# A change to a kernel

A Trainium2 kernel in raw Bass. Each change is traced through the code before it is run; then its result is given, and at the end why.

## The inputs

From the reference program:

~~~python
kernel_name = 'mk_prb_d1_jaxref_r8_603534'
_drawn_inputs = setup_inputs
def setup_inputs(seed: int=0):
    np.random.seed(seed)
    _w = jnp.asarray
    def _L0_attn_setup():
        import jax, jax.numpy as jnp
        import numpy as np
        N_HEAD = 16
        MIN_CTX = 32
        FULL_CTX = 128
        def _pruning_ratio(T):
            if T < MIN_CTX:
                return 1.0
            if T >= FULL_CTX:
                return 0.2
            progress = (T - MIN_CTX) / (FULL_CTX - MIN_CTX)
            return 0.5 - 0.3 * progress
        key = jax.random.key(seed)
        ks = jax.random.split(key, 3)
        B, T, C = (2, 256, 128)
        x = jax.random.normal(ks[0], (B, T, C), jnp.float32)
        w_attn = jax.random.normal(ks[1], (3 * C, C), jnp.float32) * 0.02
        b_attn = jnp.zeros((3 * C,), jnp.float32)
        w_proj = jax.random.normal(ks[2], (C, C), jnp.float32) * 0.02
        b_proj = jnp.zeros((C,), jnp.float32)
        return {'x': x, 'w_attn': w_attn, 'b_attn': b_attn, 'w_proj': w_proj, 'b_proj': b_proj}
    _L0_attn_in = _L0_attn_setup()
    def _L0_ffn_setup():
        import jax, jax.numpy as jnp
        import numpy as np
        B, S, D_MODEL, D_FF, E, R, TOP_K = (4, 256, 128, 512, 8, 16, 2)
        key = jax.random.key(seed)
        ks = jax.random.split(key, 9)
        sd = 1.0 / np.sqrt(D_MODEL)
        return {'hidden_states': jax.random.normal(ks[0], (B, S, D_MODEL), jnp.float32), 'wi': jax.random.normal(ks[1], (D_FF, D_MODEL), jnp.float32) * sd, 'bi': jax.random.normal(ks[2], (D_FF,), jnp.float32) * 0.01, 'wo': jax.random.normal(ks[3], (D_MODEL, D_FF), jnp.float32) * (1.0 / np.sqrt(D_FF)), 'bo': jax.random.normal(ks[4], (D_MODEL,), jnp.float32) * 0.01, 'lora_A': jax.random.normal(ks[5], (E, R, D_MODEL), jnp.float32) * sd, 'lora_B': jax.random.normal(ks[6], (E, D_FF, R), jnp.float32) * 0.02, 'gate_w': jax.random.normal(ks[7], (E, D_MODEL), jnp.float32) * sd, 'gate_b': jax.random.normal(ks[8], (E,), jnp.float32) * 0.01}
    _L0_ffn_in = _L0_ffn_setup()
    _d = {'L0_attn_x': _L0_attn_in['x'], 'L0_attn_w_attn': _L0_attn_in['w_attn'], 'L0_attn_b_attn': _L0_attn_in['b_attn'], 'L0_attn_w_proj': _L0_attn_in['w_proj'], 'L0_attn_b_proj': _L0_attn_in['b_proj'], 'L0_ffn_wi': _L0_ffn_in['wi'], 'L0_ffn_bi': _L0_ffn_in['bi'], 'L0_ffn_wo': _L0_ffn_in['wo'], 'L0_ffn_bo': _L0_ffn_in['bo'], 'L0_ffn_lora_A': _L0_ffn_in['lora_A'], 'L0_ffn_lora_B': _L0_ffn_in['lora_B'], 'L0_ffn_gate_w': _L0_ffn_in['gate_w'], 'L0_ffn_gate_b': _L0_ffn_in['gate_b']}
    _x0 = _d['L0_attn_x']
    _d['L0_attn_x'] = jax.random.normal(jax.random.fold_in(jax.random.key(seed), 1), (8, 512, 128), dtype=_x0.dtype)
    del _x0
    return _d
def setup_inputs(seed=0):
    import zlib
    import numpy as np
    out = dict(_drawn_inputs(seed))
    spreads = {'L0_attn_b_attn': (0.0, 0.531), 'L0_attn_b_proj': (0.0, 0.1)}
    factors = {'L0_attn_w_attn': 8.0,
     'L0_attn_w_proj': 3.586,
     'L0_ffn_bi': 8.0,
     'L0_ffn_bo': 6.371,
     'L0_ffn_gate_b': 23.412}
    for name, (base, spread) in spreads.items():
        noise = np.random.default_rng([zlib.crc32(name.encode()), seed]).standard_normal(out[name].shape)
        drawn = base * np.exp(spread * noise) if base else spread * noise
        out[name] = jnp.asarray(drawn.astype(out[name].dtype))
    for name, factor in factors.items():
        out[name] = (out[name] * factor).astype(out[name].dtype)
    return out
~~~

## The kernel

This version passes the check below. Parts that the changes do not touch are left out, as marked.

~~~python
from contextlib import ExitStack
import concourse.bass as bass
from concourse import mybir
F32 = mybir.dt.float32
BF16 = mybir.dt.bfloat16
ALU = mybir.AluOpType
ACT = mybir.ActivationFunctionType
AX = mybir.AxisListType.X
P = 128
B, T, C = 8, 512, 128
STEPS = 4
NH, HD = 16, 8
NA = T // P
FF, NE, R = 512, 8, 16
NF = FF // P
KEEP = max(1, int(T * 0.2)) - 1
SCALE = 1.0 / HD ** 0.5
EPS = 1e-5
BIG = 1.0e30
MARK = -3.0e38
FAST = 2
SLACK = 8 * FAST
HALVINGS = 8
REACH = 1.25
AIM = KEEP - SLACK / 2 + 0.5
PADS = SLACK
ROUNDS = -(-KEEP // 8)
WIDE = PADS + T
VW = HD + 1
Q_PART = (0, 0, 1, 1, 0, 2)
K_PART = (0, 1, 0, 1, 2, 0)
STACK = 8 * len(Q_PART)
ROWS = 96
UNITS = [(a, h, 4 // w) for a, w in ((0, 1), (1, 2), (2, 4), (3, 4)) for h in range(0, NH, 4 // w)]
NU = len(UNITS)
LAST = [max(u for u in range(NU) if UNITS[u][0] == a) for a in range(NA)]
HEADS_TO = [sum(x[2] for x in UNITS[:u + 1]) for u in range(NU)]
OFF = [P * a * (a + 1) // 2 for a in range(NA + 1)]
FOFF = [sum(T - P * x for x in range(c)) for c in range(NA + 1)]
NS_RING, NT_RING, NM_RING = 3, 2, 2
NA_RING, NP_RING = 6, 4
LAG_T, LAG_P = 3, 6
TAIL = 12
HIDDEN_AT = (14, 17, 20, 23)
FFN_JOBS = [("z", 1, "act"), ("mask0", 3, "dve"), ("mask1", 4, "dve")] + \
    [(f"h{f}{j}", HIDDEN_AT[f] + j, "act") for f in range(NF) for j in range(2)] + \
    [("down", 27, "dve")]
ATT_JOBS = [(f"yt{a}", LAST[a] + LAG_P + 2, "act") for a in range(NA)] + \
    [("proj0", 39, "dve"), ("proj1", LAST[3] + LAG_P + 4, "dve")]
PREP_AT = {
    "moments": (0, -14), "root": (0, -13), "xt": (2, -10), "q": (3, -8), "k": (4, -6),
    "rest_q": (4, -7), "second_q": (5, -6), "third_q": (6, -5),
    "rest_k": (5, -5), "second_k": (6, -4), "third_k": (7, -3),
    "gate": (8, -2), "route": (8, -1), "choices": (9, 0), "share": (10, 1),
    "s0": (11, 5), "s1": (12, 6), "s2": (13, 7), "s3": (14, 8), "v": (15, 9),
    "scan0": (12, 6), "scan1": (13, 7), "scan2": (14, 8), "scan3": (15, 9),
    "f0": (16, 10), "f1": (17, 11), "f2": (18, 12), "f3": (19, 13),
    "search": (20, 14),
    "under_narrow": (36, 30), "under_wide": (36, 31), "reach": (37, 31),
    "marks_narrow": (38, 32), "marks_wide": (38, 33),
    "top0_narrow": (39, 33), "top0_wide": (39, 34), "replace0_narrow": (39, 35), "replace0_wide": (39, 36),
    "top1_narrow": (40, 36), "top1_wide": (40, 37), "replace1_narrow": (40, 38), "replace1_wide": (40, 39),
    "flag": (41, 40),
    "mask_0": (42, 41), "mask_1": (42, 42), "mask_2": (43, 43), "mask_3": (44, 44),
}
PREP_JOBS = [("xt", "act"), ("q", "act"), ("k", "act"), ("gate", "dve"), ("v", "dve")] + \
    [(f"s{c}", "act") for c in range(NA)] + [(f"f{a}", "dve") for a in range(NA)] + [("flag", "dve")]
def at(name, n):
    return PREP_AT[name][min(n, 1)] + NU * n
SETUP_JOBS = ["w_attn", "w_in", "w_out", "lora_b", "small", "rows"]
class Plan:
    def __init__(self, steps, preps, setup):
        jobs = [(-1, (name, 0), "act") for name in SETUP_JOBS] if setup else []
        for k in range(steps):
            jobs += [(NU * k + o, (name, k), who) for name, o, who in FFN_JOBS + ATT_JOBS]
        for n in range(preps):
            jobs += [(at(name, n), (name, n), who) for name, who in PREP_JOBS]
        jobs.sort(key=lambda x: x[0])
        self.at, self.number, self.place, self.reads, self.last = {}, {}, {}, {}, []
        counts = {"act": 0, "dve": 0}
        for i, (t, key, who) in enumerate(jobs):
            self.at.setdefault(t, []).append(key)
            self.number[key] = i
            if key[0][0] == "h" and key[0][2] == "1":
                self.place[key] = self.place[key[0][:2] + "0", key[1]]
                self.last[self.place[key]] = key
            else:
                self.place[key] = len(self.last)
                self.last.append(key)
            counts[who] += 1
            self.reads[key] = (who, counts[who])
def build(nc, x, w_attn, b_attn, w_proj, b_proj, wi, bi, wo, bo, lora_a, lora_b, gate_w, gate_b, out):
    ctx = ExitStack()
    with ctx:
        def sb(name, shape, dt=F32):
            return ctx.enter_context(nc.sbuf_tensor(name, shape, dt))
        def sem(name):
            return ctx.enter_context(nc.semaphore(name))
# ... lines 99 to 116 left out
        raw_bqk = sb("raw_bqk", [2, P])
        bqk_dh = sb("bqk_dh", [2, P])
        bias_row = sb("bias_row", [1, P + NE])
        bp_row = sb("bp_row", [1, C])
        bo_row = sb("bo_row", [1, C])
        bo2_row = sb("bo2_row", [1, C])
        wq = sb("wq", [C, P])
        wk = sb("wk", [C, P])
        wv = sb("wv", [C, P])
        wi_t = sb("wi_t", [C, FF])
        wo_t = sb("wo_t", [P, NF, C])
        b_t = sb("b_t", [NE * R, FF])
        a_t = sb("a_t", [C, NE * R])
        wp_t = sb("wp_t", [P, C])
        gate_t = sb("gate_t", [C, NE])
        bi_col = sb("bi_col", [P, NF])
        bqk_col = sb("bqk_col", [P, 2])
        bias_b = sb("bias_b", [P, P + NE])
        xs = sb("xs", [P, 2, NA, C])
        stats = sb("stats", [P, NA, 6])
        mv = sb("mv", [P, NA, 2])
        var = sb("var", [P, NA])
        rstd = sb("rstd", [P, NA])
        xn = sb("xn", [P, NA, C])
        xnt = sb("xnt", [C, 2, T])
        qk32 = sb("qk32", [P, 2, T])
        parts = sb("parts", [P, 2, 3, T], BF16)
        qs = sb("qs", [ROWS, 2, NH, T], BF16)
        ks = sb("ks", [ROWS, 2, NH, T], BF16)
        va = sb("va", [P, 2, NA, NH * VW])
        s0 = sb("s0", [P, FOFF[NA]])
        ft = sb("ft", [P, FOFF[NA]])
        nf = sb("nf", [P, OFF[NA]])
        work = sb("work", [P, NA, WIDE])
        junk = sb("junk", [P, 2, T], BF16)
        greatest = sb("greatest", [P, NA])
        halves = sb("halves", [P, HALVINGS, NA])
# ... lines 154 to 182 left out
        hsum = sb("hsum", [P, NF, T])
        down = sb("down", [P, NA, C])
        mx = sb("mx", [P, NA_RING, 4])
        pr = sb("pr", [P, NP_RING, T])
# ... lines 187 to 190 left out
        def bank(name):
            return ctx.enter_context(nc.psum_tensor(name, [P, 512], F32))
# ... lines 193 to 195 left out
        ps_m = [bank(f"ps_m{i}") for i in range(NM_RING)]
        names = ["w_in", "x_in", "const", "w_prep", "scored", "masked", "shifted", "turned", "weighed",
                 "summed", "normed", "m_full", "act_read", "dve_read", "varred", "rooted", "xn_done",
                 "limited", "ruled", "split", "stacked", "less_done", "exp_done", "hot_done", "hot_wide", "scanned", "nf_done", "halved", "counted", "rested", "parted", "again",
                 "selected", "mask_done", "h_sum", "stored", "dve_chain", "pool_chain",
                 "act_chain", "sel", "zeroed"]
        s = {n: sem(n) for n in names}
        w_in, x_in, const, w_prep = s["w_in"], s["x_in"], s["const"], s["w_prep"]
        scored, masked, shifted, turned = s["scored"], s["masked"], s["shifted"], s["turned"]
        weighed, summed, normed = s["weighed"], s["summed"], s["normed"]
        m_full, act_read, dve_read = s["m_full"], s["act_read"], s["dve_read"]
        varred, rooted, xn_done, split, stacked = s["varred"], s["rooted"], s["xn_done"], s["split"], s["stacked"]
        less_done, exp_done, hot_done, hot_wide = s["less_done"], s["exp_done"], s["hot_done"], s["hot_wide"]
        scanned, nf_done, selected, mask_done = s["scanned"], s["nf_done"], s["selected"], s["mask_done"]
        h_sum, stored = s["h_sum"], s["stored"]
        dve_chain, pool_chain, act_chain, sel = s["dve_chain"], s["pool_chain"], s["act_chain"], s["sel"]
        zeroed, halved, counted, rested, parted = s["zeroed"], s["halved"], s["counted"], s["rested"], s["parted"]
        again, limited, ruled = s["again"], s["limited"], s["ruled"]
        x_d = x.rearrange("b (a p) c -> b p a c", p=P)
        out_d = out.rearrange("b (a p) c -> b p a c", p=P)
        def run_block(i, steps, preps, setup=False):
            plan = Plan(steps, preps, setup)
            into = (lambda n: 0) if setup else (lambda n: (n + 1) % 2)
            end = NU * max(steps, preps) + TAIL
            def full(name, k):
                return plan.number[name, k] + 1
            def wait_full(eng, name, k):
                eng.wait_ge(m_full, full(name, k))
            def wait_read(eng, name, k):
                who, n = plan.reads[name, k]
                eng.wait_ge(act_read if who == "act" else dve_read, n)
            def m_bank(name, k):
                return ps_m[plan.place[name, k] % NM_RING]
            with nc.Block() as block:
                def store(sp, k, part):
                    wait_read(sp, ("proj0", "proj1")[part], k)
                    lo, hi = ((0, NA - 1), (NA - 1, NA))[part]
                    b = i * STEPS + k
                    sp.dma_start(out_d[bass.ds(b, 1), :, lo:hi, :].rearrange("o p a c -> p (o a) c"),
                                 res[:, lo:hi, :]).then_inc(stored, 16)
                @block.sync
                def _(sp):
                    if setup:
                        sp.dma_start(xs[:, 0, :, :], x_d[0]).then_inc(x_in, 16)
                        sp.dma_start(raw_attn, w_attn.rearrange("(t p) c -> p t c", p=P)).then_inc(w_in, 16)
                        sp.dma_start(raw_wi, wi.rearrange("(f p) c -> p f c", p=P)).then_inc(w_in, 16)
                        sp.dma_start(raw_wo, wo).then_inc(w_in, 16)
                        for f in range(NF):
                            sp.dma_start(raw_b[:, f], lora_b[:, P * f:P * f + P, :].rearrange("e p r -> p e r"))\
                                .then_inc(w_in, 16)
                        sp.dma_start(raw_a, lora_a.rearrange("e r c -> (e r) c")).then_inc(w_in, 16)
                        sp.dma_start(raw_wp, w_proj).then_inc(w_in, 16)
                        sp.dma_start(raw_gate[:, :], gate_w).then_inc(w_in, 16)
                        sp.dma_start(raw_bi[:, :], bi.rearrange("(f p) -> f p", p=P)).then_inc(w_in, 16)
                        sp.dma_start(raw_bqk[:, :], b_attn[0:2 * P].rearrange("(t p) -> t p", p=P)).then_inc(w_in, 16)
                        sp.dma_start(bias_row[:, 0:P], b_attn[2 * P:3 * P].rearrange("(o p) -> o p", o=1))\
                            .then_inc(w_in, 16)
                        sp.dma_start(bias_row[:, P:P + NE], gate_b.rearrange("(o p) -> o p", o=1)).then_inc(w_in, 16)
                        sp.dma_start(bp_row[:, :], b_proj.rearrange("(o p) -> o p", o=1)).then_inc(w_in, 16)
                        sp.dma_start(bo_row[:, :], bo.rearrange("(o p) -> o p", o=1)).then_inc(w_in, 16)
                    def fetch(n):
                        if n >= 1:
                            wait_read(sp, "down", n - 1)
                        b = i * STEPS + (1 + n)
                        if n == STEPS - 1:
                            b = (B - STEPS) - i * (B - STEPS)
                        sp.dma_start(xs[:, into(n), :, :],
                                     x_d[bass.ds(b, 1)].rearrange("o p a c -> p (o a) c")).then_inc(x_in, 16)
                    if not setup:
                        fetch(0)
                    for k in range(max(steps, preps)):
                        if k < preps:
                            for t in range(2):
                                if t == 0 and k >= 1:
                                    sp.wait_ge(scored, NU * k)
                                if setup:
                                    sp.wait_ge(zeroed, 2)
                                sp.wait_ge(split, 2 * k + t + 1)
                                stack, part = ((qs, Q_PART), (ks, K_PART))[t]
                                for j in range(len(part)):
                                    sp.dma_start(stack[8 * j:8 * j + 8, into(k), :, :], parts[:, t, part[j], :])\
                                        .then_inc(stacked, 16)
                        if k >= 1 and steps:
                            store(sp, k - 1, 1)
                        if not setup and k + 1 < preps:
                            fetch(k + 1)
                        if k < steps:
                            store(sp, k, 0)
                    if steps:
                        store(sp, steps - 1, 1)
                        sp.wait_ge(stored, 32 * steps)
                    sp.wait_ge(stacked, 192 * preps)
                @block.gpsimd
                def _(pool):
                    chain = [0]
                    def link(ins):
                        chain[0] += 1
                        ins.then_inc(pool_chain, 1)
                        pool.wait_ge(pool_chain, chain[0])
                    if setup:
                        link(nc.gpsimd.memset(ident[:, :], 0.0))
                        nc.gpsimd.affine_select(out=ident[:, :], in_=ident[:, :], compare_op=ALU.not_equal, fill=1.0,
                                                base=0, pattern=[[-1, P]], channel_multiplier=1).then_inc(const, 1)
                        link(nc.gpsimd.memset(minus_half[:, :], -0.5))
                        link(nc.gpsimd.memset(half_mark[:, :], -MARK / 2))
                        link(nc.gpsimd.memset(not_first[:, :], 1.0))
                        link(nc.gpsimd.affine_select(out=not_first[:, 0:1], in_=not_first[:, 0:1],
                                                     compare_op=ALU.is_gt, fill=0.0, base=0, pattern=[[0, 1]],
                                                     channel_multiplier=1))
                        link(nc.gpsimd.memset(ident16[:, :], 0.0))
                        link(nc.gpsimd.affine_select(out=ident16[:, :], in_=ident16[:, :], compare_op=ALU.not_equal,
                                                     fill=1.0, base=0, pattern=[[-1, P]], channel_multiplier=1))
                        link(nc.gpsimd.memset(causal[:, :], 0.0))
                        link(nc.gpsimd.affine_select(out=causal[:, :], in_=causal[:, :], compare_op=ALU.is_ge,
                                                     fill=-BIG, base=0, pattern=[[-1, P]], channel_multiplier=1))
                        link(nc.gpsimd.iota(query[:, :], pattern=[[P, NA]], base=1, channel_multiplier=1,
                                            allow_small_or_imprecise_dtypes=True))
                        link(nc.gpsimd.iota(pad_no[:, :, :], pattern=[[0, NA], [1, PADS]], base=0, channel_multiplier=0,
                                            allow_small_or_imprecise_dtypes=True))
                        nc.gpsimd.memset(va[:, :, :, :], 1.0).then_inc(const, 1)
                    def pool_prepares(n, t):
                        if t == at("root", n):
                            pool.wait_ge(varred, n + 1)
                            if setup:
                                pool.wait_ge(pool_chain, chain[0])
                            nc.gpsimd.tensor_tensor(rstd[:, :], var[:, :], minus_half[:, :], ALU.pow).then_inc(rooted, 1)
                            pool.wait_ge(rooted, n + 1)
                            if n >= 1:
                                wait_full(pool, "xt", n - 1)
                            for a in range(NA):
                                nc.gpsimd.tensor_scalar(xn[:, a, :], xs[:, into(n), a, :], mv[:, a, 0:1],
                                                        rstd[:, a:a + 1], ALU.subtract, ALU.mult).then_inc(xn_done, 1)
                        for j in range(2):
                            if t == at(("rest_q", "rest_k")[j], n):
                                wait_read(pool, ("q", "k")[j], n)
                                nc.gpsimd.tensor_tensor(rest[:, j, :], qk32[:, j, :], parts[:, j, 0, :], ALU.subtract)\
                                    .then_inc(rested, 1)
                            if t == at(("third_q", "third_k")[j], n):
                                pool.wait_ge(parted, 2 * n + j + 1)
                                nc.gpsimd.tensor_tensor(parts[:, j, 2, :], rest[:, j, :], parts[:, j, 1, :],
                                                        ALU.subtract).then_inc(split, 1)
                        for a in range(NA):
                            if t == at(f"s{a}", n):
                                wait_read(pool, f"s{a}", n)
                                edge = s0[:, FOFF[a]:FOFF[a] + P]
                                nc.gpsimd.affine_select(out=edge, in_=edge, compare_op=ALU.is_gt, fill=0.0, base=0,
                                                        pattern=[[1, P]], channel_multiplier=-1).then_inc(ruled, 1)
                            if t == at(f"f{a}", n):
                                wait_read(pool, f"f{a}", n)
                                edge = nf[:, OFF[a] + P * a:OFF[a + 1]]
                                nc.gpsimd.tensor_tensor(edge, edge, causal[:, :], ALU.add).then_inc(nf_done, 1)
                            if t != at(f"mask_{a}", n):
                                continue
                            pool.wait_ge(limited, NA * n + a + 1)
                            edge = work[:, a, PADS + P * a:PADS + P * a + P]
                            link(nc.gpsimd.affine_select(out=edge, in_=edge, compare_op=ALU.not_equal, fill=0.0,
                                                         base=0, pattern=[[-1, P]], channel_multiplier=1))
                            if not setup:
                                pool.wait_ge(masked, NH * NA * n)
                            nc.gpsimd.tensor_tensor(mask[:, into(n), OFF[a]:OFF[a + 1]], nf[:, OFF[a]:OFF[a + 1]],
                                                    work[:, a, PADS:PADS + P * (a + 1)], ALU.subtract)\
                                .then_inc(mask_done, 1)
                    for t in range(end):
                        k, o = divmod(t, NU)
                        if k < steps:
                            a, h0, g = UNITS[o]
                            w = P * (a + 1)
                            for j in range(g):
                                col = ar[:, t % NA_RING, w * j:w * j + w]
                                pool.wait_ge(masked, NH * NA * k + HEADS_TO[o] - g + j + 1)
                                nc.gpsimd.tensor_scalar(col, col, -1.0, mx[:, t % NA_RING, j:j + 1], ALU.mult, ALU.add)\
                                    .then_inc(shifted, 1)
                        for n in range(preps):
                            pool_prepares(n, t)
                        if k < steps:
                            for f in range(NF):
                                if o == dict((n, q) for n, q, _ in FFN_JOBS)[f"h{f}1"] + 1:
                                    wait_read(pool, f"h{f}1", k)
                                    if f == 0 and k >= 1:
                                        wait_full(pool, "down", k - 1)
                                    nc.gpsimd.tensor_tensor(hsum[:, f, :], h[:, 2 * (f % 2), :], h[:, 2 * (f % 2) + 1, :],
                                                            ALU.add).then_inc(h_sum, 1)
                @block.scalar
                def _(act):
                    chain = [0]
                    def link(ins):
                        chain[0] += 1
                        ins.then_inc(act_chain, 1)
                    def copy(dst, src, name, k, last=True, **kw):
                        ins = nc.scalar.activation(dst, src, ACT.Identity, **kw)
                        ins.then_inc(act_read if last else act_chain, 1)
                    if setup:
                        wait_full(act, "w_attn", 0)
# ... lines 389 to 440 left out
                    for t in range(end):
                        k, o = divmod(t, NU)
                        for name, n in plan.at.get(t, []):
# ... lines 444 to 462 left out
                            elif name[0] == "s":
# ... lines 464 to 469 left out
                                nc.scalar.activation(s0[:, FOFF[j]:FOFF[j] + w], m[:, 0:w], ACT.Relu,
                                                     scale=not_first[:, min(j, 1):min(j, 1) + 1]).then_inc(act_read, 1)
                            elif name == "z":
                                if n >= 1:
# ... lines 474 to 498 left out
                def _(pe):
                    def fill(name, n):
# ... lines 501 to 533 left out
                        elif name in ("q", "k"):
                            wait_read(pe, "xt", n)
                            last = nc.tensor.matmul(m[:, :], (wq if name == "q" else wk)[:, :], xnt[:, c, :],
                                                    start=True, stop=True)
# ... lines 538 to 611 left out
                    def turn(u):
                        k, o = divmod(u, NU)
                        a, h0, g = UNITS[o]
                        pe.wait_ge(shifted, NH * NA * k + HEADS_TO[o])
                        if u >= NT_RING:
                            pe.wait_ge(weighed, u - NT_RING + 1)
                        for j in range(g * (a + 1)):
                            last = nc.tensor.transpose(ps_t[u % NT_RING][:, P * j:P * j + P],
                                                       ar[:, u % NA_RING, P * j:P * j + P], ident[:, :])
                        last.then_inc(turned, 1)
                    def weigh(u):
# ... lines 623 to 633 left out
                        last.then_inc(summed, 1)
                    if setup:
                        for name in SETUP_JOBS:
                            fill(name, 0)
# ... lines 638 to 647 left out
                def _(dve):
                    chain = [0]
                    def link(ins):
                        chain[0] += 1
                        ins.then_inc(dve_chain, 1)
                        dve.wait_ge(dve_chain, chain[0])
                    if setup:
                        for stack in (qs, ks):
                            nc.vector.memset(stack[:, 0].rearrange("p h t -> p (h t)").bitcast(F32), 0.0)\
# ... lines 657 to 661 left out
                        nc.vector.tensor_copy(bqk_dh[:, :].rearrange("t (d h) -> t d h", d=HD),
                                              raw_bqk[:, :].rearrange("t (h d) -> t d h", d=HD)).then_inc(w_prep, 1)
                        nc.vector.tensor_scalar(bo2_row[:, :], bo_row[:, :], 2.0, None, ALU.mult).then_inc(w_prep, 1)
                    def constants():
                        for stack in (qs, ks):
                            nc.vector.memset(stack[:, 1].rearrange("p h t -> p (h t)").bitcast(F32), 0.0)\
                                .then_inc(zeroed, 1)
                        dve.wait_ge(const, 2)
                        link(nc.vector.reciprocal(reach[:, :], query[:, :]))
                        link(nc.vector.tensor_scalar(reach[:, :], reach[:, :], REACH * KEEP, 1.0, ALU.mult, ALU.min))
                        link(nc.vector.tensor_scalar(all_low[:, :], query[:, :], KEEP + 0.5, None, ALU.is_lt))
                        for a in range(NA):
                            w = P * (a + 1)
                            link(nc.vector.memset(few[:, a:a + 1], float(w - AIM if a < 2 else w - 2 * AIM)))
                    def moments(n):
                        c = into(n)
                        dve.wait_ge(x_in, 16 * (n + 1))
                        for a in range(NA):
                            last = nc.vector.bn_stats(stats[:, a, :], xs[:, c, a, :])
                            last.then_inc(dve_chain, 1)
                            chain[0] += 1
                        dve.wait_ge(dve_chain, chain[0])
                        for a in range(NA):
                            nc.vector.bn_aggr(mv[:, a, :], stats[:, a, :]).then_inc(dve_chain, 1)
                            chain[0] += 1
                        dve.wait_ge(dve_chain, chain[0])
                        nc.vector.tensor_scalar(var[:, :], mv[:, :, 1], EPS, None, ALU.add).then_inc(varred, 1)
                    def wide(col):
                        return col.rearrange("p (a o) -> p a o", o=1).to_broadcast([P, NA, NE])
                    def choose(j):
                        link(nc.vector.tensor_reduce(best[:, j, :], logit[:, :, :], AX, ALU.max))
                        link(nc.vector.tensor_tensor(eq[:, :, :], logit[:, :, :], wide(best[:, j, :]), ALU.is_equal))
                        link(nc.vector.tensor_tensor(tie[:, :, :], eq[:, :, :], rank[:, :, :], ALU.mult))
                        link(nc.vector.tensor_reduce(best[:, 2 + j, :], tie[:, :, :], AX, ALU.max))
                        ins = nc.vector.tensor_tensor(hot[:, j], tie[:, :, :], wide(best[:, 2 + j, :]), ALU.is_equal)
                        return ins
                    def route(n):
                        wait_full(dve, "gate", n)
                        if setup:
                            wait_read(dve, "rows", 0)
                        if n >= 1:
                            dve.wait_ge(hot_wide, 2 * n)
                        m = m_bank("gate", n)
                        nc.vector.tensor_tensor(
                            logit[:, :, :], m[:, 0:NA * NE].rearrange("p (a e) -> p a e", e=NE),
                            bias_b[:, P:P + NE].rearrange("p (o e) -> p o e", o=1).to_broadcast([P, NA, NE]), ALU.add)\
                            .then_inc(dve_read, 1)
                        dve.wait_ge(dve_read, plan.reads["gate", n][1])
                        link(choose(0))
                    def route_second(n):
                        link(nc.vector.tensor_tensor(less[:, :, 0:NE], logit[:, :, :], wide(best[:, 0, :]), ALU.subtract))
                        link(nc.vector.tensor_scalar(eq[:, :, :], hot[:, 0], -BIG, None, ALU.mult))
                        link(nc.vector.tensor_tensor(logit[:, :, :], logit[:, :, :], eq[:, :, :], ALU.add))
                        link(choose(1))
                        link(nc.vector.tensor_tensor(hot[:, 1], hot[:, 1], hot[:, 0], ALU.subtract))
                        nc.vector.tensor_tensor(less[:, :, NE:NE + 1].rearrange("p a o -> p (a o)"), best[:, 1, :],
                                                best[:, 0, :], ALU.subtract).then_inc(less_done, 1)
                    def share(n):
                        dve.wait_ge(exp_done, n + 1)
                        link(nc.vector.tensor_reduce(den[:, :], expd[:, :, 0:NE], AX, ALU.add))
                        link(nc.vector.reciprocal(den[:, :], den[:, :]))
                        c = into(n)
                        link(nc.vector.tensor_scalar(vsum[:, c, :], expd[:, :, NE:NE + 1].rearrange("p a o -> p (a o)"),
                                                     1.0, None, ALU.add))
                        link(nc.vector.tensor_tensor(vsum[:, c, :], vsum[:, c, :], den[:, :], ALU.mult))
                    def forget(n, j):
                        if j == 0 and n >= 1:
                            wait_full(dve, f"f{NA - 1}", n - 1)
                        w = T - P * j
                        link(nc.vector.memset(ft[:, FOFF[j]:FOFF[j] + 1], 0.0))
                        dve.wait_ge(ruled, NA * n + j + 1)
                        nc.vector.tensor_tensor_scan(ft[:, FOFF[j] + 1:FOFF[j] + w], ones[:, 0:w - 1],
                                                     s0[:, FOFF[j]:FOFF[j] + w - 1], 0.0, ALU.mult, ALU.add)\
                            .then_inc(scanned, 1)
                    def search_start(n):
                        dve.wait_ge(dve_read, plan.reads[f"f{NA - 1}", n][1])
                        link(nc.vector.tensor_tensor(step_to[:, :], greatest[:, :], reach[:, :], ALU.mult))
                        for r in range(HALVINGS):
                            link(nc.vector.tensor_scalar(halves[:, r, :], step_to[:, :], 0.5 ** (r + 1), None, ALU.mult))
                        nc.vector.tensor_copy(cut[:, :], halves[:, 0, :]).then_inc(halved, 1)
                    def search_count(n, r):
                        dve.wait_ge(halved, (HALVINGS + 1) * n + r + 1)
                        if r == 0:
                            dve.wait_ge(nf_done, NA * (n + 1))
                            if n >= 1:
                                dve.wait_ge(mask_done, NA * n)
                        for a in (0, 1):
                            w = P * (a + 1)
                            chain[0] += 1
                            nc.vector.tensor_scalar(work[:, a, PADS:PADS + w], nf[:, OFF[a]:OFF[a + 1]], cut[:, a:a + 1],
                                                    None, ALU.is_lt, ALU.add, accum_out=above[:, a:a + 1])\
                                .then_inc(dve_chain, 1)
                    def search_step(n, r):
                        dve.wait_ge(dve_chain, chain[0])
                        dve.wait_ge(counted, 2 * HALVINGS * n + 2 * (r + 1))
                        link(nc.vector.tensor_tensor(step_to[:, :], above[:, :], few[:, :], ALU.is_ge))
                        link(nc.vector.scalar_tensor_tensor(out=step_to[:, :], in0=step_to[:, :], scalar=-0.5,
                                                            in1=halves[:, r, :], op0=ALU.add, op1=ALU.mult))
                        nc.vector.tensor_tensor(cut[:, :], cut[:, :], step_to[:, :], ALU.add).then_inc(halved, 1)
                    def under_threshold(n, tiles):
                        if 0 in tiles:
                            dve.wait_ge(halved, (HALVINGS + 1) * (n + 1))
                            link(nc.vector.scalar_tensor_tensor(out=cut[:, :], in0=all_low[:, :], scalar=-BIG / 10,
                                                                in1=cut[:, :], op0=ALU.mult, op1=ALU.add))
                        for a in tiles:
                            chain[0] += 1
                            nc.vector.tensor_scalar(work[:, a, PADS:PADS + P * (a + 1)], nf[:, OFF[a]:OFF[a + 1]],
                                                    cut[:, a:a + 1], None, ALU.is_ge, ALU.add,
                                                    accum_out=count[:, a:a + 1]).then_inc(dve_chain, 1)
                    def in_reach():
                        dve.wait_ge(dve_chain, chain[0])
                        link(nc.vector.tensor_scalar(bad[:, 0, :], count[:, :], KEEP + 0.5, None, ALU.is_gt))
                        link(nc.vector.scalar_tensor_tensor(out=bad[:, 1, :], in0=all_low[:, :], scalar=1000.0,
                                                            in1=count[:, :], op0=ALU.mult, op1=ALU.add))
                        link(nc.vector.tensor_scalar(bad[:, 1, :], bad[:, 1, :], KEEP - SLACK - 0.5, None, ALU.is_lt))
                        nc.vector.tensor_tensor(bad[:, 0, :], bad[:, 0, :], bad[:, 1, :], ALU.add).then_inc(sel, 1)
                        link(nc.vector.tensor_scalar(count[:, :], count[:, :], SLACK - KEEP, None, ALU.add))
                        link(nc.vector.tensor_tensor(pads01[:, :, :], pad_no[:, :, :],
                                                     count[:, :].rearrange("p (a o) -> p a o", o=1)
                                                     .to_broadcast([P, NA, PADS]), ALU.is_lt))
                        link(nc.vector.tensor_scalar(work[:, :, 0:PADS], pads01[:, :, :], 3.1e38, MARK, ALU.mult, ALU.add))
                    def marks(tiles):
                        for a in tiles:
                            chain[0] += 1
                            data = work[:, a, PADS:PADS + P * (a + 1)]
                            nc.vector.scalar_tensor_tensor(out=data, in0=data, scalar=MARK, in1=nf[:, OFF[a]:OFF[a + 1]],
                                                           op0=ALU.mult, op1=ALU.add).then_inc(dve_chain, 1)
                        dve.wait_ge(dve_chain, chain[0])
                    def eight_largest(tiles):
                        dve.wait_ge(dve_chain, chain[0])
                        for a in tiles:
                            chain[0] += 1
                            nc.vector.max(top8[:, a, :], work[:, a, 0:PADS + P * (a + 1)]).then_inc(dve_chain, 1)
                    def replace_largest(tiles):
                        dve.wait_ge(dve_chain, chain[0])
                        for a in tiles:
                            chain[0] += 1
                            row = work[:, a, 0:PADS + P * (a + 1)]
                            nc.vector.match_replace(row, top8[:, a, :], row, MARK).then_inc(dve_chain, 1)
                    def rounds_from_scratch(n):
                        wait_full(dve, "flag", n)
                        nc.vector.tensor_reduce(flag[:, :], m_bank("flag", n)[0:1, 0:NA], AX, ALU.add).then_inc(dve_read, 1)
                        dve.wait_ge(dve_read, plan.reads["flag", n][1])
                        dve.wait_ge(dve_chain, chain[0])
# ... lines 806 to 826 left out
                    for t in range(end):
                        k, o = divmod(t, NU)
                        for name, n in plan.at.get(t, []):
# ... lines 830 to 832 left out
                            if name == "v":
                                wait_full(dve, name, n)
                                if setup:
                                    wait_read(dve, "rows", 0)
                                    dve.wait_ge(const, 2)
                                elif n >= 1:
                                    dve.wait_ge(summed, NU * n)
                                for a in range(NA):
                                    ins = nc.vector.tensor_tensor(
                                        va[:, into(n), a, :].rearrange("p (h d) -> p h d", d=VW)[:, :, 0:HD],
                                        m[:, P * a:P * a + P].rearrange("p (h d) -> p h d", d=HD),
                                        bias_b[:, 0:P].rearrange("p (h d) -> p h d", d=HD), ALU.add)
                                ins.then_inc(dve_read, 1)
                            elif name == "gate":
# ... lines 847 to 849 left out
                            elif name[0] == "f":
                                a = int(name[1])
                                wait_full(dve, name, n)
                                if n >= 1 and a == 0:
                                    dve.wait_ge(mask_done, NA * n)
                                nc.vector.tensor_scalar(nf[:, OFF[a]:OFF[a + 1]], m[:, 0:P * (a + 1)], -1.0, None,
                                                        ALU.mult, ALU.min, accum_out=greatest[:, a:a + 1])\
                                    .then_inc(dve_read, 1)
                            elif name[0:4] == "mask":
                                j = int(name[4])
                                wait_full(dve, name, n)
                                wait_read(dve, "z", n)
                                if n >= 1:
                                    wait_full(dve, f"h{NF - 1}1", n - 1)
                                nc.vector.tensor_tensor(zm[:, j, :], m[:, :], z[:, :], ALU.mult).then_inc(dve_read, 1)
                            elif name == "down":
                                wait_full(dve, name, n)
                                for a in range(NA):
                                    ins = nc.vector.scalar_tensor_tensor(
                                        out=down[:, a, :], in0=m[:, P * a:P * a + P], scalar=vsum[:, n % 2, a:a + 1],
                                        in1=xs[:, n % 2, a, :], op0=ALU.mult, op1=ALU.add)
                                ins.then_inc(dve_read, 1)
                            elif name[0:4] == "proj":
                                lo, hi = ((0, NA - 1), (NA - 1, NA))[int(name[4])]
                                wait_full(dve, name, n)
                                wait_read(dve, "down", n)
                                if n >= 1:
                                    dve.wait_ge(stored, 32 * n)
                                nc.vector.tensor_tensor(res[:, lo:hi, :].rearrange("p a c -> p (a c)"),
                                                        m[:, 0:P * (hi - lo)],
                                                        down[:, lo:hi, :].rearrange("p a c -> p (a c)"), ALU.add)\
                                    .then_inc(dve_read, 1)
                        if k < steps:
                            a, h0, g = UNITS[o]
                            w = P * (a + 1)
                            dve.wait_ge(scored, t + 1)
                            if t >= NA_RING:
                                dve.wait_ge(turned, t - NA_RING + 1)
                            if h0 == 0 and k >= 1:
                                dve.wait_ge(mask_done, NA * (k - 1) + a + 1)
                            for j in range(g):
                                nc.vector.tensor_tensor_reduce(
                                    out=ar[:, t % NA_RING, w * j:w * j + w], in0=ps_s[t % NS_RING][:, w * j:w * j + w],
                                    in1=mask[:, k % 2, OFF[a]:OFF[a + 1]], scale=1.0, scalar=MARK, op0=ALU.add, op1=ALU.max,
                                    accum_out=mx[:, t % NA_RING, j:j + 1]).then_inc(masked, 1)
                        for kk in range(steps):
                            for a in range(NA):
                                if t == NU * kk + LAST[a] + LAG_P:
# ... lines 898 to 903 left out
                                    nc.vector.tensor_tensor(
                                        y[:, a, :, :], o3[:, :, 0:HD],
                                        rec[:, :].rearrange("p (h o) -> p h o", o=1).to_broadcast([P, NH, HD]), ALU.mult)\
                                        .then_inc(normed, 1)
                        for n in range(preps):
                            if t == at("moments", n):
                                moments(n)
                                if setup:
                                    constants()
                            if t == at("route", n):
# ... lines 914 to 941 left out
                def _(sp):
                    for one in s.values():
                        sp.sem_clear(one)
        run_block(0, 0, 1, setup=True)
        with nc.Fori(0, B // STEPS) as i:
            run_block(i, STEPS, STEPS)
_INS = ['L0_attn_x', 'L0_attn_w_attn', 'L0_attn_b_attn', 'L0_attn_w_proj', 'L0_attn_b_proj', 'L0_ffn_wi', 'L0_ffn_bi',
        'L0_ffn_wo', 'L0_ffn_bo', 'L0_ffn_lora_A', 'L0_ffn_lora_B', 'L0_ffn_gate_w', 'L0_ffn_gate_b']
def kernel(**inputs):
# ... lines 951 to 956 left out
    for name in _INS:
        a = _np.ascontiguousarray(inputs[name])
        arrays[f"in_{name}"] = a
        args.append(nc.dram_tensor(f"in_{name}", a.shape, _mybir.dt.from_np(a.dtype), kind="ExternalInput").ap())
    out = nc.dram_tensor("out", (8, 512, 128), _mybir.dt.float32, kind="ExternalOutput").ap()
# ... lines 962 to 965 left out
~~~

## The check

Each version is built for the chip and then run in the instruction-level simulator with its race detector on. The run must end, and the outputs must be finite and agree with the reference within bounds. A version can fail by a data race, a semaphore race, a deadlock, NaN or inf, wrong values, a read of memory that it has not written, or a refusal by the build. The simulator fills memory that was never written with NaN and refuses most reads of bytes that still belong to an earlier tile. The race detector takes semaphore waits and drains, with what follows from them, as order. Queue order serves between TensorE's matmuls and transposes, except in the row-tile case below; on another engine it does not order a compute instruction's write after an earlier compute instruction's read, whatever the distance. It also counts as data races, when nothing orders them, two engines on one PSUM bank and 32-partition quadrant, reads included; two matmuls from different row tiles of one tiling mode into one bank and quadrant; and two Pool instructions in which different Q7 cores both read or both write the same 16 partitions, the cores being counted from each operand's start partition. A wait on an engine's compute instruction covers its earlier compute instructions. Most reads of SBUF or PSUM bytes last written under another tensor's name are refused, padding included.

## Change 1, to the kernel above

~~~diff
--- before.py
+++ after.py
@@ -8,6 +8,7 @@
 AX = mybir.AxisListType.X
 P = 128
 B, T, C = 8, 512, 128
+XN = 4
 STEPS = 4
 NH, HD = 16, 8
 NA = T // P
@@ -48,9 +49,9 @@
 ATT_JOBS = [(f"yt{a}", LAST[a] + LAG_P + 2, "act") for a in range(NA)] + \
     [("proj0", 39, "dve"), ("proj1", LAST[3] + LAG_P + 4, "dve")]
 PREP_AT = {
-    "moments": (0, -14), "root": (0, -13), "xt": (2, -10), "q": (3, -8), "k": (4, -6),
-    "rest_q": (4, -7), "second_q": (5, -6), "third_q": (6, -5),
-    "rest_k": (5, -5), "second_k": (6, -4), "third_k": (7, -3),
+    "moments": (0, -20), "root": (0, -19), "xt": (2, -14), "q": (3, -12), "k": (4, -10),
+    "rest_q": (4, -11), "second_q": (5, -10), "third_q": (6, -9),
+    "rest_k": (5, -9), "second_k": (6, -8), "third_k": (7, -7),
     "gate": (8, -2), "route": (8, -1), "choices": (9, 0), "share": (10, 1),
     "s0": (11, 5), "s1": (12, 6), "s2": (13, 7), "s3": (14, 8), "v": (15, 9),
     "scan0": (12, 6), "scan1": (13, 7), "scan2": (14, 8), "scan3": (15, 9),
@@ -132,7 +133,7 @@
         bi_col = sb("bi_col", [P, NF])
         bqk_col = sb("bqk_col", [P, 2])
         bias_b = sb("bias_b", [P, P + NE])
-        xs = sb("xs", [P, 2, NA, C])
+        xs = sb("xs", [P, XN, NA, C])
         stats = sb("stats", [P, NA, 6])
         mv = sb("mv", [P, NA, 2])
         var = sb("var", [P, NA])
@@ -216,6 +217,7 @@
         def run_block(i, steps, preps, setup=False):
             plan = Plan(steps, preps, setup)
             into = (lambda n: 0) if setup else (lambda n: (n + 1) % 2)
+            x_into = (lambda n: 0) if setup else (lambda n: (n + 1) % XN)
             end = NU * max(steps, preps) + TAIL
             def full(name, k):
                 return plan.number[name, k] + 1
@@ -254,15 +256,16 @@
                         sp.dma_start(bp_row[:, :], b_proj.rearrange("(o p) -> o p", o=1)).then_inc(w_in, 16)
                         sp.dma_start(bo_row[:, :], bo.rearrange("(o p) -> o p", o=1)).then_inc(w_in, 16)
                     def fetch(n):
-                        if n >= 1:
-                            wait_read(sp, "down", n - 1)
+                        if n >= XN - 1:
+                            wait_read(sp, "down", n - (XN - 1))
                         b = i * STEPS + (1 + n)
                         if n == STEPS - 1:
                             b = (B - STEPS) - i * (B - STEPS)
-                        sp.dma_start(xs[:, into(n), :, :],
+                        sp.dma_start(xs[:, x_into(n), :, :],
                                      x_d[bass.ds(b, 1)].rearrange("o p a c -> p (o a) c")).then_inc(x_in, 16)
                     if not setup:
-                        fetch(0)
+                        for n in range(min(preps, 2)):
+                            fetch(n)
                     for k in range(max(steps, preps)):
                         if k < preps:
                             for t in range(2):
@@ -277,8 +280,8 @@
                                         .then_inc(stacked, 16)
                         if k >= 1 and steps:
                             store(sp, k - 1, 1)
-                        if not setup and k + 1 < preps:
-                            fetch(k + 1)
+                        if not setup and k + 2 < preps:
+                            fetch(k + 2)
                         if k < steps:
                             store(sp, k, 0)
                     if steps:
@@ -323,7 +326,7 @@
                             if n >= 1:
                                 wait_full(pool, "xt", n - 1)
                             for a in range(NA):
-                                nc.gpsimd.tensor_scalar(xn[:, a, :], xs[:, into(n), a, :], mv[:, a, 0:1],
+                                nc.gpsimd.tensor_scalar(xn[:, a, :], xs[:, x_into(n), a, :], mv[:, a, 0:1],
                                                         rstd[:, a:a + 1], ALU.subtract, ALU.mult).then_inc(xn_done, 1)
                         for j in range(2):
                             if t == at(("rest_q", "rest_k")[j], n):
@@ -677,7 +680,7 @@
                         c = into(n)
                         dve.wait_ge(x_in, 16 * (n + 1))
                         for a in range(NA):
-                            last = nc.vector.bn_stats(stats[:, a, :], xs[:, c, a, :])
+                            last = nc.vector.bn_stats(stats[:, a, :], xs[:, x_into(n), a, :])
                             last.then_inc(dve_chain, 1)
                             chain[0] += 1
                         dve.wait_ge(dve_chain, chain[0])
@@ -867,7 +870,7 @@
                                 for a in range(NA):
                                     ins = nc.vector.scalar_tensor_tensor(
                                         out=down[:, a, :], in0=m[:, P * a:P * a + P], scalar=vsum[:, n % 2, a:a + 1],
-                                        in1=xs[:, n % 2, a, :], op0=ALU.mult, op1=ALU.add)
+                                        in1=xs[:, n % XN, a, :], op0=ALU.mult, op1=ALU.add)
                                 ins.then_inc(dve_read, 1)
                             elif name[0:4] == "proj":
                                 lo, hi = ((0, NA - 1), (NA - 1, NA))[int(name[4])]
~~~

### Trace

1. The diff, hunk by hunk.
 - `XN = 4` is a new constant.
 - `PREP_AT` moves the second offsets (for n >= 1): `moments` -14 to -20, `root` -13 to -19, `xt` -10 to -14, and the q/k, rest, second and third entries 4 earlier. First offsets stay.
 - `xs` becomes `[P, XN, NA, C]`, two more slots.
 - `x_into` is (n + 1) % 4 in the loop block and 0 in setup.
 - `fetch` waits for `down` of n - 3 when n >= 3, and writes `xs[:, x_into(n)]`.
 - The prologue calls `fetch` for n = 0 and 1, and the loop calls `fetch(k + 2)`. The semaphore is `x_in`.
 - Pool's `xn` source, DVE's `bn_stats` source and `down`'s `in1` take the new index.

2. Slots. Prep n holds the sample for step n + 1.
 - `x_into` gives n=0 to 1, n=1 to 2, n=2 to 3 and n=3 to 0.
 - `down` reads `xs[:, n % XN]`, so k=0 reads 0, k=1 reads 1, k=2 reads 2 and k=3 reads 3.
 - Step 0 needs slot 0. Setup writes `xs[:, 0, :, :]` for the first trip, and prep 3 of the previous trip writes it for the second.
 - Every reader meets the right sample under the right name, so the indices agree.

3. Is a slot overwritten while still read? In a trip, `fetch(0..2)` write slots 1, 2 and 3, last read in the previous trip, whose block has ended. Only `fetch(3)` writes a slot read in this trip, slot 0, by `down` 0. Its guard is `wait_read(sp, "down", n - (XN - 1))`, which is `down` 0. Pool and `bn_stats` do not read slot 0 in this trip before prep 3. That wait closes the question.

4. Schedule. `UNITS` has 4 + 8 + 16 + 16 = 44 entries, so NU = 44.
 - Prep 1 has `moments` at 24, `root` 25, `xt` 30, `q` 32, `rest_q` 33, `k` 34, `second_q` 34, `third_q` 35, `rest_k` 35, `second_k` 36 and `third_k` 37.
 - Prep 2 adds 44, so `moments` is at 68. Prep 3 has `moments` at 112.
 - From `xt` on, the spacings are those of the old table. `root` to `xt` widens from 3 to 5.
 - No time is negative, since the second offset is used only with n >= 1.

5. Do `mv`, `var` and `rstd` of prep 0 survive until read? DVE rewrites `mv` at t=24. Pool reads it at t=0. Between them DVE executes `dve.wait_ge(ruled, NA * n + j + 1)` at t = 12 to 15, on Pool instructions later than those reads, and such a wait covers Pool's earlier ones. For prep 2 at 68, the `ruled` waits of prep 1 come at 50 to 53. Pool's rewrite of `rstd` follows `varred`, which DVE gives after those waits. Ordered.

6. `xn` is rewritten at t=25 after `wait_full(pool, "xt", n - 1)`. `xnt` slot 0 is rewritten at t=30. The last hidden job of step 0 is at 23 + 1 = 24, an act job numbered before `xt` 1, so if ScalarE evacuates jobs in plan order it has already waited past that matmul. The guards for `xnt`, `qk32` and `parts` on ScalarE, and most of those in `fill`, are in omitted lines and stay undecided.

7. The `m` ring. Around prep 1 the order is `down` 27, `xt` 30, `q` 32, `k` 34, `yt2` 35, `proj0` 39. `Plan` sorts by time and derives `number`, `place` and `reads` from that same sort, so waits and banks move together. Nothing printed uses the old order as a literal.

8. Can SP starve anything?
 - `fetch(2)` follows `split` 2 (about t=7), long before 68.
 - `fetch(3)` sits in k=1 after `scored` 44, `split` 4 (t=37) and `store(0, 1)`, which waits for `proj1` of step 0 at 43 + 6 + 4 = 53. It also needs `down` 0 at 27. All precede t=112.
 - The stacking of prep 1 waits for `scored` 44 and for `third_k` at 37.
 
 No cycle appears in the printed lines.

9. Space. `xs` grows by 2 * 4 * 128 * 4 = 4096 bytes per partition. Several tensors are declared in omitted lines, so the total cannot be formed. Operand kinds and dtypes are unchanged.

10. Semaphore `x_in`. In the passing code, who is in flight at once? `fetch(0)` is issued. Then SP waits `split` 1 and 2, which come from Pool after `xn` of prep 0, which needs `varred` 1, which follows `dve.wait_ge(x_in, 16)`. Only then is `fetch(1)` issued. Each next fetch likewise follows the previous wait, so one DMA at a time raises `x_in`.

11. In the changed code the prologue is `for n in range(min(preps, 2)): fetch(n)`. With preps = 4, both `fetch(0)` and `fetch(1)` are issued back to back. Neither waits, since n >= 3 is false. Each ends in `.then_inc(x_in, 16)`. DVE at t=0 executes `dve.wait_ge(x_in, 16 * (n + 1))` with n = 0, a wait for 16, and then `bn_stats` reads slot 1.

12. Does queue order save it? "DMA: Bandwidth & Descriptors" of the Trainium skill says that two DMAs through one engine or queue do not complete in order. It also says that when two in-flight DMAs share a semaphore, the later one's increments can fill the earlier one's count. So 16 can be made partly of `fetch(1)`'s increments, while slot 1 has not landed. No other wait stands between DVE and slot 1. The wait can be met by different increments.

13. Later trips of the same pattern. `fetch(2)` is issued after `split` 2 at about t=7, while the wait for 32 in `moments(1)` stands at t=24. `fetch(1)` and `fetch(2)` may thus be in flight together before that wait. `fetch(3)` follows `split` 4 of prep 1, which is after `moments(1)` but not after `moments(2)` at 68, so the wait for 48 is in the same position. The setup block has one `x_in` DMA and is clean.

14. Weighing. The ring indices, the `down` guard and the moved times hold as far as printed. The double issue on `x_in` is met at the start of the first loop trip, whatever the timing, because no ordering exists between the two increments. Its data consequence, an early read of slot 1, has the same cause and could be reported as a data race. The ambiguous wait itself is the more direct report. A space refusal stays possible but unsupported. The forecast is a semaphore race on `x_in`.

Verdict before the run: it fails with a semaphore race (chance of passing: 10 in 100).

### Result

The version failed with a semaphore race.

~~~text
SemaphoreRace: DVE (I-5401) waits for semaphore $101 x_in >= 16, which can be met by SP (I-757) (incremented it to 16) and also by SP (I-764) (incremented it to 32): on hardware the wait may pass after either.
~~~

## Trying a fix

Steps 11 to 13 found this fault. DVE's wait for x_in >= 16 is `moments(0)` at the loop trip's start; SP (I-757) and SP (I-764) are `fetch(0)` and `fetch(1)` of the new prologue, raising x_in to 16 and 32. Neighbouring fetches get separate semaphores; alternating two also mends the later pairs.

~~~diff
--- before.py
+++ after.py
@@ -200,5 +200,5 @@
                  "limited", "ruled", "split", "stacked", "less_done", "exp_done", "hot_done", "hot_wide", "scanned", "nf_done", "halved", "counted", "rested", "parted", "again",
                  "selected", "mask_done", "h_sum", "stored", "dve_chain", "pool_chain",
-                 "act_chain", "sel", "zeroed"]
+                 "act_chain", "sel", "zeroed", "x_odd"]
         s = {n: sem(n) for n in names}
         w_in, x_in, const, w_prep = s["w_in"], s["x_in"], s["const"], s["w_prep"]
@@ -263,5 +263,6 @@
                             b = (B - STEPS) - i * (B - STEPS)
                         sp.dma_start(xs[:, x_into(n), :, :],
-                                     x_d[bass.ds(b, 1)].rearrange("o p a c -> p (o a) c")).then_inc(x_in, 16)
+                                     x_d[bass.ds(b, 1)].rearrange("o p a c -> p (o a) c"))\
+                            .then_inc((x_in, s["x_odd"])[n % 2], 16)
                     if not setup:
                         for n in range(min(preps, 2)):
@@ -679,5 +680,5 @@
                     def moments(n):
                         c = into(n)
-                        dve.wait_ge(x_in, 16 * (n + 1))
+                        dve.wait_ge((x_in, s["x_odd"])[n % 2], 16 * (n // 2 + 1))
                         for a in range(NA):
                             last = nc.vector.bn_stats(stats[:, a, :], xs[:, x_into(n), a, :])
~~~

Each semaphore now has one open fetch. `fetch(2)` follows `split` 2, hence `moments(0)`; `fetch(3)` follows `split` 4, hence `moments(1)`. The waits count 16, 16, 32, 32, and `s.values()` clears the new name too. One more semaphore is a small cost. The first run stopped early, so the earlier `xt`, `q` and `k` times could still expose a guard in left-out lines; their kept spacing makes that unlikely. Chance of passing: 87 in 100.

The patched version passed the check.

The run confirms the cure: `fetch(0)` and `fetch(1)` can still overlap, but on different semaphores, and later fetches on each follow its earlier wait. It adds no wait, so the deeper prefetch stays; the price is one more semaphore. The three edits were tested only together, and the patched version was not run on a chip. The forecast's doubt about left-out guards brought no fault. `c = into(n)` in `moments` is now unused and could be removed.

## Why change 1 failed

The deciding rule, from the message and the Trainium skill's "DMA: Bandwidth & Descriptors": loads in flight together on one semaphore need not complete in issue order, so the later one may fill the count.

Before the change, each `fetch(k + 1)` came after SP's `split` waits, which follow DVE's `x_in` wait through `varred`.

On a chip, `bn_stats` could read rows that have not landed; the page reports stale partitions from this pattern on trn2. This kernel on a chip: not run.

The trace in hindsight. Steps 10 to 12 decided it. In step 4, "From `xt` on, the spacings are those of the old table" holds only up to `third_k`: `gate` stays at -2, so the gap from `third_k` to `gate` widens from 1 to 5.

Step 13's later pairs follow from the same rule, though no message shows them; the alternating semaphores cover them too. Steps 6 and 9 rested on left-out lines. The patched version settles those doubts for the checker: the build found space, and no fault was reported on `xnt`, `qk32` or `parts`.

To carry over. When a prefetch is deepened so that two DMAs can be in flight on one semaphore, find for each intermediate wait what orders the next DMA after that wait, or after the increments that the wait counts. Where nothing does and the overlap is wanted, give the DMAs separate semaphores. A larger buffer ring protects the data slots, not the semaphore's count.
